# A change to a kernel

A Trainium2 kernel in raw Bass. Each change is traced through the code before it is run; then its result is given, and at the end why.

## The inputs

The reference program's inputs, by name, type and shape:

~~~text
x: float32 [8, 256, 256]
ctx_1024: float32 [8, 256, 256]
mask_Bx1xSxS2_if1: int32 [8, 1, 256, 256]
mask_BxSxS2_if1: int32 [8, 256, 256]
L0_xattn_wq: float32 [256, 256]
L0_xattn_bq: float32 [256]
L0_xattn_wk: float32 [256, 256]
L0_xattn_bk: float32 [256]
L0_xattn_wv: float32 [256, 256]
L0_xattn_bv: float32 [256]
L0_xattn_wo: float32 [256, 256]
L0_xattn_bo: float32 [256]
L0_ffn_W1: float32 [8, 256, 1024]
L0_ffn_b1: float32 [8, 1024]
L0_ffn_W2: float32 [8, 1024, 256]
L0_ffn_b2: float32 [8, 256]
L0_ffn_Wr: float32 [256, 8]
L0_ffn_br: float32 [8]
L1_ffn_w_gate: int32 [768, 256]
L1_ffn_w_up: int32 [768, 256]
L1_ffn_w_down: int32 [256, 768]
L2_xattn_Wq: float32 [256, 256]
L2_xattn_Wkv: float32 [512, 256]
L2_xattn_Wo: float32 [256, 256]
L2_ffn_Wg: float32 [256, 8]
L2_ffn_bg: float32 [8]
L2_ffn_W1: float32 [8, 256, 1024]
L2_ffn_b1: float32 [8, 1024]
L2_ffn_W2: float32 [8, 1024, 256]
L2_ffn_b2: float32 [8, 256]
L3_xattn_Wq: float32 [256, 256]
L3_xattn_bq: float32 [256]
L3_xattn_Wk: float32 [256, 256]
L3_xattn_bk: float32 [256]
L3_xattn_Wv: float32 [256, 256]
L3_xattn_bv: float32 [256]
L3_xattn_Wo: float32 [256, 256]
L3_xattn_bo: float32 [256]
L3_ffn_g_info: float32 [12, 2, 256]
L3_ffn_W_qkv: float32 [256, 768]
L3_ffn_W_proj: float32 [256, 256]
L3_ffn_b_proj: float32 [256]
~~~

## The kernel

This version passes the check below. Parts that the changes do not touch are left out, as marked.

~~~python
from contextlib import ExitStack
import numpy as np
import concourse.bass as bass
from concourse import mybir
F32 = mybir.dt.float32
BF16 = mybir.dt.bfloat16
I32 = mybir.dt.int32
U32 = mybir.dt.uint32
ALU = mybir.AluOpType
ACT = mybir.ActivationFunctionType
AX = mybir.AxisListType
P = 128
B, S, D = 8, 256, 256
TOK = B * S
NT = TOK // P
# ... lines 16 to 18 left out
EPS = 1e-5
# ... lines 20 to 28 left out
class Scope:
    def __init__(self, nc, name):
        self.nc, self.name, self.ctx, self.sems, self.blocks = nc, name, ExitStack(), [], ExitStack()
# ... lines 32 to 45 left out
    def sb(self, name, shape, dt=F32):
        return self.ctx.enter_context(self.nc.sbuf_tensor(f"{self.name}_{name}", shape, dt))
    def ps(self, name, shape, dt=F32):
        return self.ctx.enter_context(self.nc.psum_tensor(f"{self.name}_{name}", shape, dt))
    def sem(self, name):
        self.sems.append(self.ctx.enter_context(self.nc.semaphore(f"{self.name}_{name}")))
# ... lines 52 to 82 stand in the diff
        W = {n: s.sb(n, [P, DC, D]) for n in names}
        Bc = {n: s.sb(n, [P, DC]) for n in ("bq", "bk") if w.get(n) is not None}
        Br = {n: s.sb(n, [P, D]) for n in ("bv", "bo") if w.get(n) is not None}
        xn = s.sb("xn", [P, 2, QT, D])
# ... lines 87 to 120 left out
        if groups is not None:
# ... lines 122 to 130 left out
            m_zero = s.sem("m_zero")
# ... lines 132 to 137 stand in the diff
        psT = [s.ps(f"psT{i}", [P, 2, 2, P]) for i in range(2)]
# ... lines 139 to 144 left out
        w_in, x_norm = s.sem("w_in"), s.sem("x_norm")
# ... lines 146 to 160 left out
        n_w = len(W) + len(Bc) + len(Br) + (2 if rope is not None else 0) + (4 if groups is not None else 0)
# ... lines 162 to 173 left out
        block = s.block()
        @block.sync
        def _(sp):
            for n, t in W.items():
                sp.dma_start(t[:], w[n].rearrange("(c p) n -> p c n", p=P)).then_inc(w_in, 16)
            for n, t in list(Bc.items()) + list(Br.items()):
                sp.dma_start(t[:], w[n]).then_inc(w_in, 16)
            if groups is not None:
                for n, t in (("sel", rg_sel), ("own", rg_own), ("fold", rg_fold), ("one", rg_one)):
                    sp.dma_start(t[:], w[n]).then_inc(w_in, 16)
            if rope is not None:
                sp.dma_start(cosT[:], rope[0]).then_inc(w_in, 16)
                sp.dma_start(sinT[:], rope[1]).then_inc(w_in, 16)
# ... lines 187 to 449 left out
        def _(act):
            def read_q(b, p):
# ... lines 452 to 455 left out
                for c in range(DC):
                    if "bq" in Bc:
                        last = nc.scalar.activation(qf[:, p, c, :], at_q[:, c * S:c * S + S], ACT.Identity,
                                                    bias=bqs[:, c:c + 1], scale=scale)
# ... lines 460 to 489 left out
            def attend(b, p, prev, following):
                if topk is not None and not prev:
                    copy_scores(b, 0, prev)
                for n in range(STEPS):
# ... lines 494 to 507 left out
                    if topk is not None:
                        if n >= 2 or prev:
                            act.wait_ge(picked, STEPS * b + n - 1)
                        for e in range(2):
                            h = h0 + e
                            last = nc.scalar.activation(expd[:, n % 2, e, :], sc_sb[:, n % 4, e, :], ACT.Exp,
                                                        bias=nmax[:, qt, h:h + 1])
# ... lines 515 to 520 left out
                        for e in range(2):
                            h = h0 + e
                            last = nc.scalar.activation(rest[:, n % 2, e, :], left[:, n % 2, e, :], ACT.Exp,
                                                        bias=nmax[:, qt, h:h + 1])
# ... lines 525 to 527 left out
                        for e in range(2):
                            h = h0 + e
                            last = nc.scalar.activation(top_exp[:, e, :], top8[:, n % 2, e, :], ACT.Exp,
                                                        bias=nmax[:, qt, h:h + 1], accum_out=rsum[:, p, qt, h:h + 1])
# ... lines 532 to 535 left out
                    for e in range(2):
                        h = h0 + e
                        last = nc.scalar.activation(prob[:, n % 4, e, :], bank[n % 2][:, e * S:e * S + S], ACT.Exp,
                                                    bias=nmax[:, qt, h:h + 1], accum_out=rsum[:, p, qt, h:h + 1])
                    last.then_inc(exp_done, 1)
                    if groups is not None and n == 5:
# ... lines 542 to 547 stand in the diff
                act.wait_ge(bqs_set, 1)
            read_q(0, 0)
# ... lines 550 to 561 left out
        def _(dve):
# ... lines 563 to 569 left out
            def normalise(b, p, reuse):
                if reuse:
                    dve.wait_ge(xT_ps, b - 1)
                for t in range(QT):
                    last = nc.vector.tensor_scalar(xn[:, p, t, :], x[:, b * QT + t, :], mean[:, bass.ds(b * QT + t, 1)],
                                                   rstd[:, bass.ds(b * QT + t, 1)], ALU.subtract, ALU.mult)
                last.then_inc(x_norm, 1)
# ... lines 577 to 678 left out
            def registers_dve(b, p, n):
# ... lines 680 to 688 left out
                if n == 6:
                    dve.wait_ge(rg_exp, b + 1)
                    nc.vector.reciprocal(rg_inv[:], rg_sum[:]).then_inc(rg_step, 1)
# ... lines 692 to 707 left out
            def invert_sums(b, p, qt):
                dve.wait_ge(exp_done if topk is None else sum_done, STEPS * b + (qt + 1) * PER_QT)
                nc.vector.reciprocal(inv[:], rsum[:, p, qt, :]).then_inc(inv_set, 1)
# ... lines 711 to 719 left out
            def add_out(b, qt):
                dve.wait_ge(out_ps, QT * b + qt + 1)
                xt = x[:, b * QT + qt, :]
                if "bo" in Br:
                    nc.vector.tensor_tensor(obias[:], psX[:, D:2 * D], Br["bo"][:], ALU.add).then_inc(out_b, 1)
# ... lines 725 to 728 left out
            def attend(b, p, pair, prev, following):
                if following:
                    normalise(b + 1, 1 - p, prev)
                for n in range(STEPS):
# ... lines 733 to 754 left out
                    if following and n == 1:
# ... lines 756 to 761 stand in the diff
                nc.vector.tensor_copy(rg_two[:], rg_one[:]).then_inc(rg_mix, 1)
# ... lines 763 to 777 left out
def paired_attention(nc, name, x, ident, rstd, mean, evens, scale, w, o_at, ctxT=None, rope=None, groups=None):
    NQ, LATE = 4 * B, 5
    LAST = NQ + 11
    with Scope(nc, name) as s:
        W = {n: s.sb(n, [P, DC, D]) for n in ("wq", "wk", "wv", "wo")}
# ... lines 783 to 788 stand in the diff
        kvT = s.sb("kvT", [P, 2, DC, S]) if ctxT is not None else xnT
# ... lines 790 to 818 left out
        w_in, bqs_set, nmean_set, x_norm, bo_in, vd_one, nm_zero = (
            s.sem(n) for n in ("w_in", "bqs_set", "nmean_set", "x_norm", "bo_in", "vd_one", "nm_zero"))
# ... lines 821 to 829 left out
        n_w = 4 + len(Bc) + len(Br) + 1 + (2 if rope is not None else 0) + (4 if groups is not None else 0)
# ... lines 831 to 846 left out
        block = s.block()
        @block.sync
        def _(sp):
# ... lines 850 to 864 left out
            for n in ("wq", "wk", "wv"):
                sp.dma_start(W[n][:], w[n].rearrange("(c p) n -> p c n", p=P)).then_inc(w_in, 16)
# ... lines 867 to 869 left out
            sp.dma_start(even[:], evens).then_inc(w_in, 16)
            for n, t in list(Bc.items()) + list(Br.items()):
                sp.dma_start(t[:], w[n]).then_inc(w_in, 16)
            if groups is not None:
                for n, t in (("sel", rg_sel), ("own", rg_own), ("fold", rg_fold), ("one", rg_one)):
                    sp.dma_start(t[:], w[n]).then_inc(w_in, 16)
# ... lines 876 to 895 left out
        def _(pe):
# ... lines 897 to 1008 left out
            pe.wait_ge(w_in, 16 * n_w)
# ... lines 1010 to 1042 left out
                if groups is not None and t == 3 and b < B:
                    register_turns(b)
# ... lines 1045 to 1050 stand in the diff
                    n = b * QT + t
                    last = nc.gpsimd.tensor_scalar(xn[:, b % 2, t, :], x[:, n, :], nmean[:, n:n + 1], rstd[:, n:n + 1],
                                                   ALU.add, ALU.mult)
                last.then_inc(x_norm, 1)
                if "bo" in Br:
                    pool.wait_ge(x_norm, b + 1)
                    nc.gpsimd.tensor_tensor(x[:, b * QT:b * QT + QT, :], x[:, b * QT:b * QT + QT, :],
                                            Br["bo"][:].unsqueeze(1).to_broadcast([P, QT, D]), ALU.add).then_inc(bo_in, 1)
# ... lines 1059 to 1102 left out
            def normalise_out(y):
                b, c = y // 2, y % 2
                pool.wait_ge(inv_set, y + 1)
                if b >= 2 and c == 0:
                    pool.wait_ge(out_ps, b - 1)
# ... lines 1108 to 1118 stand in the diff
            q_parted(0)
# ... lines 1120 to 1132 left out
        def _(act):
# ... lines 1134 to 1141 left out
            def read_q(b):
# ... lines 1143 to 1148 left out
                if "bq" in Bc:
                    for c in range(DC):
                        last = nc.scalar.activation(qf[:, b % 2, c, :], src[:, c, :], ACT.Identity, bias=bqs[:, c:c + 1], scale=scale)
# ... lines 1152 to 1154 left out
            def read_k(b):
# ... lines 1156 to 1161 left out
                if "bk" in Bc:
                    for c in range(DC):
                        last = nc.scalar.activation(kf[:, b % 2, c, :], src[:, c, :], ACT.Identity, bias=Bc["bk"][:, c:c + 1], scale=1.0)
# ... lines 1165 to 1179 left out
            def register_exp(b):
                act.wait_ge(rg_max, b + 1)
                if b:
# ... lines 1183 to 1188 stand in the diff
                act.wait_ge(bqs_set, 1)
# ... lines 1190 to 1209 left out
        def _(dve):
            swap = [i ^ 1 for i in range(32)]
            def read_v(b):
# ... lines 1213 to 1219 left out
                if "bv" in Br:
                    for t in range(QT):
                        last = nc.vector.tensor_tensor(dst[:, t], src[:, t], Br["bv"][:].rearrange("p (h d) -> p h d", d=DK), ALU.add)
# ... lines 1223 to 1249 left out
            def invert(y):
# ... lines 1251 to 1253 left out
                nc.vector.reciprocal(rinv[:, y % 2, :], osum[:, y % 2, 1, :]).then_inc(inv_set, 1)
            def add_out(b):
# ... lines 1256 to 1258 left out
                else:
                    dve.wait_ge(x_norm, b + 1)
# ... lines 1261 to 1275 left out
            def register_probs(b):
# ... lines 1277 to 1279 left out
                nc.vector.reciprocal(rg_inv[:], rg_sum[:]).then_inc(rg_inv_set, 1)
# ... lines 1281 to 1305 left out
            def register_mix(b):
                dve.wait_ge(o_set, 2 * (b + 1))
# ... lines 1308 to 1313 stand in the diff
            dve.wait_ge(vd_one, 1)
            dve.wait_ge(w_in, 16 * n_w)
# ... lines 1316 to 1362 left out
class Counted:
    def __init__(self, sem):
        self.sem, self.base = sem, 0
def moe(nc, dma, name, k_top, x, ident, rstd, mean, c, wr, br, table, slots_x, slots_y):
# ... lines 1367 to 1369 left out
    with Scope(nc, name) as o:
        slot = o.sb("slot", [P, KT], U32)
        gate = o.sb("gate", [P, k_top, NT])
        widx = o.sb("widx", [P, NB], U32)
# ... lines 1374 to 1379 stand in the diff
            ex = s.sb("ex", [P, NT, E])
# ... lines 1381 to 1398 left out
            w_in, zero_set, zeroed, x_norm, t_done, t_read, l_done = (
                s.sem(n) for n in ("w_in", "zero_set", "zeroed", "x_norm", "t_done", "t_read", "l_done"))
# ... lines 1401 to 1406 left out
            def _(sp):
                sp.dma_start(wr_sb[:], wr.rearrange("(c p) e -> p c e", p=P)).then_inc(w_in, 16)
                sp.dma_start(br_sb[:], br).then_inc(w_in, 16)
                sp.wait_ge(zero_set, 1)
                for j in range(M):
                    sp.dma_start(slots_x[j * 2 * P:(j + 1) * 2 * P, :].rearrange("(p r) d -> p (r d)", r=2), zero[:])\
                        .then_inc(zeroed, 16)
                sp.dma_start(slots_x[2 * M * P:NB * P, :], zero[:, 0:D]).then_inc(zeroed, 16)
            @block.tensor
            def _(pe):
                pe.wait_ge(w_in, 32)
                for t in range(NT + 1):
                    if t < NT:
                        pe.wait_ge(x_norm, t + 1)
                        if t >= 2:
                            pe.wait_ge(t_read, t - 1)
                        for c_ in range(DC):
                            mm = nc.tensor.transpose(psT[t % 2][:, c_ * P:c_ * P + P], xn[:, t, c_ * P:c_ * P + P], ident[:])
                        mm.then_inc(t_done, 1)
                    if t >= 1:
                        u = t - 1
                        pe.wait_ge(t_read, u + 1)
                        for c_ in range(DC):
                            mm = nc.tensor.matmul(psL[:, u * E:u * E + E], xT[:, u % 2, c_, :], wr_sb[:, c_, :],
                                                  start=(c_ == 0), stop=(c_ == DC - 1))
                        mm.then_inc(l_done, 1)
                pe.wait_ge(hot_done, 1)
                hot_rows = hot[:].rearrange("p k t e -> p (k t e)")
                nc.tensor.matmul(psR[:, 0:KT * E], c["before"][:], hot_rows, start=True, stop=True)
                nc.tensor.matmul(psR[:, 256:256 + KT * E], c["ones"][:], hot_rows, start=True, stop=True)\
                    .then_inc(ranked, 1)
            @block.scalar
            def _(act):
                def read_t(t, k, again):
                    act.wait_ge(t_done, t + 1)
                    if again:
# ... lines 1443 to 1448 stand in the diff
                    for k in range(2):
                        read_t(i * 2 + k, k, True)
                act.wait_ge(exp_in, 1)
                if k_top == 1:
                    nc.scalar.activation(ex[:], lg2[:], ACT.Exp).then_inc(exp_out, 1)
                else:
                    nc.scalar.activation(ex[:, :, 0], lg2[:, :, 0], ACT.Exp).then_inc(exp_out, 1)
            @block.gpsimd
            def _(pool):
                pool.wait_ge(slot_done, 1)
                pool.wait_ge(x_norm, NT)
                pool.wait_ge(zeroed, 16 * (M + 1))
                for k in range(k_top):
                    for t in range(NT):
                        pool.indirect_dma_start(
                            out=slots_x, out_offset=bass.IndirectOffsetOnAxis(ap=slot[:, k * NT + t:k * NT + t + 1], axis=0),
                            in_=xn[:, t, :], in_offset=None).then_inc(scattered.sem, 16)
                pool.wait_ge(scattered.sem, scattered.base + 16 * KT)
            @block.vector
            def _(dve):
                n_steps = [0]
                def then(ins):
                    n_steps[0] += 1
# ... lines 1472 to 1480 stand in the diff
                for t in range(NT):
# ... lines 1482 to 1486 left out
                if k_top == 1:
                    nc.vector.tensor_tensor(lg2[:], lg[:], top[:, :, 0:1].to_broadcast([P, NT, E]),
                                            ALU.subtract).then_inc(exp_in, 1)
                else:
                    nc.vector.tensor_tensor(lg2[:, :, 0], top[:, :, 1], top[:, :, 0], ALU.subtract).then_inc(exp_in, 1)
# ... lines 1492 to 1500 left out
                if k_top == 1:
                    then(nc.vector.tensor_reduce(gsum[:], ex[:], AX.X, ALU.add))
                    then(nc.vector.reciprocal(gate[:, 0, :], gsum[:]))
                else:
                    then(nc.vector.tensor_scalar(gsum[:], ex[:, :, 0], 1.0, None, ALU.add))
                    then(nc.vector.reciprocal(gate[:, 0, :], gsum[:]))
# ... lines 1507 to 1516 left out
                then(nc.vector.tensor_tensor(first[:], nb_end[:], nb[:], ALU.subtract))
                then(nc.vector.tensor_scalar(first[:], first[:], float(P), None, ALU.mult))
                then(nc.vector.tensor_tensor(pos[:], incl[:], tot[:].rearrange("p n e -> p e n"), ALU.subtract))
# ... lines 1520 to 1535 left out
        with Scope(nc, f"{name}_ffn") as s:
# ... lines 1537 to 1545 left out
            idx_set, t_done, t_read, h_done, g_done, y_ps, y_done = (
                s.sem(n) for n in ("idx_set", "t_done", "t_read", "h_done", "g_done", "y_ps", "y_done"))
# ... lines 1548 to 1583 left out
            def _(sp):
                def load(j, p, again):
                    if again:
                        sp.wait_ge(t_done, j - 1)
                    sp.dma_start(xs[:, p, :], slots_x[bass.ds(j * P, P), :]).then_inc(x_in[p], 16)
                def store(j, p):
                    sp.wait_ge(y_done, j + 1)
                    sp.dma_start(slots_y[bass.ds(j * P, P), :], y[:, p, :]).then_inc(y_out[p], 16)
                load(0, 0, False)
                load(1, 1, False)
                load(2, 0, True)
                with sp.Fori(0, M - 1) as i:
                    for k in range(2):
                        load(i * 2 + k + 3, 1 - k, True)
                        store(i * 2 + k, k)
                for j in range(NB - 3, NB):
                    store(j, j % 2)
                sp.wait_ge(y_out[0], 16 * (M + 1))
                sp.wait_ge(y_out[1], 16 * M)
# ... lines 1603 to 1652 left out
            def _(act):
                def gelu(j, p, again):
                    if again:
                        act.wait_ge(y_ps, j - 1)
                    for f in range(FC):
                        if f % 4 == 0:
                            act.wait_ge(h_done, 2 * j + f // 4 + 1)
                        nc.scalar.activation(hT[:, p, f, :], psH[2 * p + f // 4][:, f % 4, :], ACT.Gelu,
                                             bias=wt1[:, p, ROW_B1 + f:ROW_B1 + f + 1]).then_inc(g_done, 1)
                gelu(0, 0, False)
                gelu(1, 1, False)
                with act.Fori(1, M) as i:
                    for k in range(2):
                        gelu(i * 2 + k, k, True)
                gelu(NB - 1, 0, True)
            @block.vector
            def _(dve):
                def read_t(j, p, again):
                    dve.wait_ge(t_done, j + 1)
# ... lines 1672 to 1698 left out
        with Scope(nc, f"{name}_back") as s:
# ... lines 1700 to 1704 left out
            def _(pool):
                for t in range(NT):
                    for k in range(k_top):
                        n = k * NT + t
                        pool.indirect_dma_start(out=yb[:, n, :], out_offset=None, in_=slots_y,
                                                in_offset=bass.IndirectOffsetOnAxis(ap=slot[:, n:n + 1], axis=0))\
                            .then_inc(back[t].sem, 16)
            @block.vector
            def _(dve):
                for k in range(k_top):
                    for t in range(NT):
                        if k == 0:
                            dve.wait_ge(back[t].sem, back[t].base + 16 * k_top)
                        else:
                            dve.wait_ge(added, t + 1)
                        nc.vector.scalar_tensor_tensor(out=x[:, t, :], in0=yb[:, k * NT + t, :], scalar=gate[:, k, t:t + 1],
                                                       in1=x[:, t, :], op0=ALU.mult, op1=ALU.add).then_inc(added, 1)
# ... lines 1722 to 1729 left out
def alignment(nc, x, ident, rstd, mean, consts, ctx, ctxT, dist):
    with Scope(nc, "dtw") as s:
# ... lines 1732 to 1737 stand in the diff
        bb = s.sb("bb", [P, 2, S])
# ... lines 1739 to 1751 left out
        du, side, on = d, (xn, xsq), xm2
# ... lines 1753 to 1757 left out
        ends_ps = psE[:, 0:2 * QT * B].rearrange("p (k q b) -> p k q b", k=2, q=QT)
# ... lines 1759 to 1766 stand in the diff
        col_set = s.sem("col_set")
# ... lines 1768 to 1771 left out
        block = s.block()
        @block.sync
        def _(sp):
            def load(b):
                if b >= 4:
                    sp.wait_ge(d_ps, b - 3)
# ... lines 1778 to 1785 left out
            for b in range(B):
                if b >= 1 and b + 3 < B:
                    load(b + 3)
                sp.wait_ge(dd_done, b + 1)
# ... lines 1790 to 1800 left out
        def _(pe):
            def turn(b):
                pe.wait_ge(x_norm, b + 1)
                if b >= 2:
                    pe.wait_ge(m2_done, b - 1)
                    pe.wait_ge(sq_done, b - 1)
# ... lines 1807 to 1810 left out
                mm.then_inc(t_done, 1)
            def distances(b):
                pe.wait_ge(a_in[b % 4], 16 * (b // 4 + 1))
                pe.wait_ge(m2_done, b + 1)
                if b >= 2:
                    pe.wait_ge(d2_done, b - 1)
# ... lines 1817 to 1820 left out
                mm.then_inc(d_ps, 1)
                pe.wait_ge(sq_done, b + 1)
                if b >= 2:
                    pe.wait_ge(b_read, b - 1)
# ... lines 1825 to 1827 left out
                mm.then_inc(b_ps, 1)
# ... lines 1829 to 1855 left out
            for b in range(B):
# ... lines 1857 to 1862 left out
                                              ctx_sb[:, b * QT + q, :], start=(q == 0), stop=(q == QT - 1))
# ... lines 1864 to 1872 stand in the diff
                    n = b * QT + t
                    ins = nc.gpsimd.tensor_scalar(xn[:, b % 2, t, :], x[:, n, :], nmean[:, n:n + 1], rstd[:, n:n + 1],
                                                  ALU.add, ALU.mult)
                ins.then_inc(x_norm, 1)
                if b == 1:
                    nc.gpsimd.memset(d[:], 0.0).then_inc(pad_set, 1)
                if b == 3:
                    nc.gpsimd.memset(r[:], BIG).then_inc(corner, 1)
            pool.wait_ge(corner, 1)
            nc.gpsimd.memset(r[0:B, 0, 1:2], 0.0).then_inc(corner, 1)
            for t in (left, dg, uz):
                nc.gpsimd.memset(t[:, :, 0:1], 0.0).then_inc(col_set, 1)
            nc.gpsimd.memset(v[:, :, 0:1], 0.0).then_inc(col_set, 1)
            nc.gpsimd.memset(entry[:, CH - 1:CH], TOP - S + 0.5).then_inc(col_set, 1)
        @block.scalar
        def _(act):
            def squares(b):
                act.wait_ge(t_done, b + 1)
                act.wait_ge(m2_done, b + 1)
                if b >= 2:
                    act.wait_ge(b_ps, b - 1)
                nc.scalar.activation(xsq[:, b % 2, :, :].rearrange("p c n -> p (c n)"), psT[b % 2][:], ACT.Square)\
                    .then_inc(sq_done, 1)
            def row_norms(b):
                act.wait_ge(b_ps, b + 1)
                if b >= 2:
                    act.wait_ge(d2_done, b - 1)
                nc.scalar.activation(bb[:, b % 2, :], psB[b % 2][:, 0:S], ACT.Copy).then_inc(b_read, 1)
            def roots(b):
                act.wait_ge(d2_done, b + 1)
# ... lines 1903 to 1908 stand in the diff
                if b < B:
                    for t in range(QT):
                        n = b * QT + t
                        if n >= 2:
                            act.wait_ge(aa_done, n - 1)
                        nc.scalar.activation(junk[:, n % 2, :], ctx_sb[:, n, :], ACT.Square,
                                             accum_out=aa[:, n:n + 1]).then_inc(aa_done, 1)
# ... lines 1916 to 1918 left out
                if b:
                    roots(b - 1)
            act.wait_ge(corner, 2)
            for t in range(LAG, SLOTS):
                act.wait_ge(moved, t - LAG + 1)
                nc.scalar.activation(r[:, 0, 2 + t:3 + t], psS[t % 2][:, 0:1], ACT.Identity,
                                     bias=consts["outside"][:, 0:1], scale=1.0).then_inc(passed, 1)
            act.wait_ge(e_read, 1)
            for b in range(B):
                if b >= 2:
                    act.wait_ge(laid, b - 1)
                for q in range(QT):
                    for k, sign in enumerate((-4.0, 4.0)):
                        ins = nc.scalar.activation(side[k][:, b % 2, q, :], consts["down"][:], ACT.Relu, bias=ends[:, k, q, b:b + 1],
# ... lines 1933 to 1935 left out
        def _(dve):
            def minus_two(b):
                dve.wait_ge(t_done, b + 1)
                if b >= 2:
                    dve.wait_ge(d_ps, b - 1)
                nc.vector.tensor_scalar(xm2[:, b % 2, :, :].rearrange("p c n -> p (c n)"), psT[b % 2][:], -2.0, None,
                                        ALU.mult).then_inc(m2_done, 1)
            def squared(b):
                dve.wait_ge(d_ps, b + 1)
                dve.wait_ge(b_read, b + 1)
                dve.wait_ge(aa_done, QT * (b + 1))
                if b >= 2:
                    dve.wait_ge(dd_out[b % 2], 16 * (b // 2))
                for t in range(QT):
                    n = b * QT + t
# ... lines 1951 to 1956 stand in the diff
                    minus_two(b + 1)
# ... lines 1958 to 1973 left out
            done = [0]
            def then(ins):
                done[0] += 1
                ins.then_inc(chain, 1)
                dve.wait_ge(chain, done[0])
# ... lines 1979 to 1998 left out
            nc.vector.tensor_tensor(dv[:], exits[:, 1:], exits[:, 0:SLOTS], ALU.subtract).then_inc(row_set, 1)
# ... lines 2000 to 2037 left out
def gated_ffn(nc, name, x, ident, rstd, mean, w_gate, w_up, w_down):
    with Scope(nc, name) as s:
        raw = {n: s.sb(f"raw_{n}", sh, I32) for n, sh in (("g", [P, DC, HID]), ("u", [P, DC, HID]), ("d", [P, HC, D]))}
# ... lines 2041 to 2046 stand in the diff
        w_in = [s.sem(f"w_in{n}") for n in "gud"]
        w_set, x_norm, t_done, t_read, gu_done, silu_done, h_done, y_ps, x_done = (
            s.sem(n) for n in ("w_set", "x_norm", "t_done", "t_read", "gu_done", "silu_done", "h_done", "y_ps", "x_done"))
# ... lines 2050 to 2052 left out
        block = s.block()
        @block.sync
        def _(sp):
            for q, (n, src) in enumerate((("g", w_gate), ("u", w_up), ("d", w_down))):
                sp.dma_start(raw[n][:], src.rearrange("(c p) n -> p c n", p=P)).then_inc(w_in[q], 16)
        @block.tensor
        def _(pe):
            def up(b, p, again):
                pe.wait_ge(x_norm, b + 1)
                pe.wait_ge(t_read, b)
                for c in range(DC):
                    for t in range(QT):
                        mm = nc.tensor.transpose(psT[:, c * S + t * P:c * S + t * P + P], xn[:, p, t, c * P:c * P + P], ident[:])
                mm.then_inc(t_done, 1)
# ... lines 2067 to 2100 left out
        def _(act):
            def silu(b, p, again):
                for q in range(G):
                    k = par(b, p, q)
                    act.wait_ge(gu_done, G * b + q + 1)
# ... lines 2106 to 2111 stand in the diff
                for k in range(2):
                    silu(i * 2 + k, k, True)
        @block.vector
        def _(dve):
            def normalise(b, p, again):
                if again:
                    dve.wait_ge(t_done, b - 1)
                for t in range(QT):
                    ins = nc.vector.tensor_scalar(xn[:, p, t, :], x[:, b * QT + t, :], mean[:, bass.ds(b * QT + t, 1)],
                                                  rstd[:, bass.ds(b * QT + t, 1)], ALU.subtract, ALU.mult)
                ins.then_inc(x_norm, 1)
            def hidden(b, p, again):
                dve.wait_ge(t_done, b + 1)
# ... lines 2125 to 2134 left out
            def add(b):
# ... lines 2136 to 2143 stand in the diff
                nc.vector.tensor_scalar(W[n][:].rearrange("p c n -> p (c n)"), raw[n][:].rearrange("p c n -> p (c n)"),
# ... lines 2145 to 2162 left out
def find_groups(nc, name, x, ident, rstd, mean, wq, qg, regs, flags):
    with Scope(nc, name) as s:
        wq_sb, g_sb, reg = s.sb("wq", [P, DC, D]), s.sb("g", [P, H, DK]), s.sb("reg", [P, NT])
        xn, xT = s.sb("xn", [P, 2, D]), s.sb("xT", [P, 2, DC, P])
# ... lines 2167 to 2171 left out
        sim, t1 = s.sb("sim", [P, NT]), s.sb("t1", [P, NT])
# ... lines 2173 to 2178 stand in the diff
        (w_in, x_norm, t_done, t_read, q_ps, q_read, step, g_in, g_out, n_in, n_out, e_in, e_out, c_done, f_done, r_done,
         stored) = (s.sem(n) for n in ("w_in", "x_norm", "t_done", "t_read", "q_ps", "q_read", "step", "g_in", "g_out",
                                       "n_in", "n_out", "e_in", "e_out", "c_done", "f_done", "r_done", "stored"))
        block = s.block()
        @block.sync
        def _(sp):
            sp.dma_start(wq_sb[:], wq.rearrange("(c p) n -> p c n", p=P)).then_inc(w_in, 16)
            sp.dma_start(g_sb[:], qg.rearrange("p (h d) -> p h d", h=H)).then_inc(w_in, 16)
            sp.dma_start(reg[:], regs).then_inc(w_in, 16)
            sp.wait_ge(r_done, 1)
            sp.dma_start(flags.rearrange("f (t p) -> (f t) p", p=P), rows[:]).then_inc(stored, 16)
            sp.wait_ge(stored, 16)
        @block.tensor
        def _(pe):
            pe.wait_ge(w_in, 48)
            def tile(t, k, again):
                pe.wait_ge(x_norm, t + 1)
                if again:
                    pe.wait_ge(t_read, t - 1)
                for c in range(DC):
                    mm = nc.tensor.transpose(psT[k][:, c * P:c * P + P], xn[:, k, c * P:c * P + P], ident[:])
                mm.then_inc(t_done, 1)
                pe.wait_ge(t_read, t + 1)
                if again:
                    pe.wait_ge(q_read, t - 1)
                for c in range(DC):
                    mm = nc.tensor.matmul(psQ[k][:, 0:D], xT[:, k, c, :], wq_sb[:, c, :], start=(c == 0), stop=(c == DC - 1))
                mm.then_inc(q_ps, 1)
            tile(0, 0, False)
            tile(1, 1, False)
            with pe.Fori(1, NT // 2) as i:
                for k in range(2):
                    tile(i * 2 + k, k, True)
            pe.wait_ge(c_done, 1)
# ... lines 2213 to 2218 stand in the diff
                for k in range(2):
                    act.wait_ge(q_ps, i * 2 + k + 1)
                    nc.scalar.activation(q[:, i * 2 + k, :], psQ[k][:, 0:D], ACT.Copy).then_inc(q_read, 1)
            act.wait_ge(n_in, 1)
            nc.scalar.activation(root[:], n2[:], ACT.Sqrt).then_inc(n_out, 1)
        @block.gpsimd
        def _(pool):
            pool.wait_ge(e_in, 1)
            nc.gpsimd.partition_all_reduce(ends_all[:], ends[:], P, bass.bass_isa.ReduceOp.max).then_inc(e_out, 1)
        @block.vector
        def _(dve):
            n = [0]
            def then(ins):
# ... lines 2232 to 2237 stand in the diff
            dve.wait_ge(g_out, 1)
            then(nc.vector.reciprocal(gr[:], gs[:]))
            then(nc.vector.tensor_tensor(gq[:], g_sb[:], gr[:].unsqueeze(2).to_broadcast([P, H, DK]), ALU.mult))
            def tile(t, k, again):
                if again:
                    dve.wait_ge(t_done, t - 1)
                nc.vector.tensor_scalar(xn[:, k, :], x[:, t, :], mean[:, bass.ds(t, 1)], rstd[:, bass.ds(t, 1)],
                                        ALU.subtract, ALU.mult).then_inc(x_norm, 1)
                dve.wait_ge(t_done, t + 1)
# ... lines 2247 to 2265 left out
            then(nc.vector.reciprocal(root[:], root[:]))
# ... lines 2267 to 2276 left out
            then(nc.vector.reciprocal(inv[:], span[:]))
# ... lines 2278 to 2282 left out
            then(nc.vector.tensor_tensor(t1[:], col[:, 0, :], reg[:], ALU.subtract))
# ... lines 2284 to 2286 left out
def program(nc, t, out):
    with Scope(nc, "all") as s:
        x = s.sb("x", [P, NT, D])
        ident = s.sb("ident", [P, P])
        rstd, mean = s.sb("rstd", [P, NT]), s.sb("mean", [P, NT])
        parts_at = nc.dram_tensor("parts_at", (2, 2, 3, D, S), BF16, kind="Internal").ap()
        consts = {"before": s.sb("before", [P, P]), "ones": s.sb("ones", [P, P]), "iota": s.sb("iota", [P, S]),
                  "lane": s.sb("lane", [P, 1]), "down": s.sb("down", [P, S]), "shift": s.sb("shift", [P, P]),
                  "outside": s.sb("outside", [P, 1]), "chunk_of": s.sb("chunk_of", [P, P]), "chunk_is": s.sb("chunk_is", [P, CH]),
                  "batch_of": s.sb("batch_of", [P, B]), "batch_rows": s.sb("batch_rows", [B, P])}
# ... lines 2297 to 2302 left out
        with Scope(nc, "start") as s0:
# ... lines 2304 to 2306 left out
            def _(sp):
                sp.dma_start(x[:], t["x"].rearrange("b (t p) d -> p (b t) d", p=P)).then_inc(loaded, 16)
                sp.dma_start(ident[:], t["c_ident"]).then_inc(loaded, 16)
                for n, a in consts.items():
                    sp.dma_start(a[:], t[f"c_{n}"]).then_inc(loaded, 16)
# ... lines 2312 to 2339 stand in the diff
        w.update({k: t[f"c_rg_{k}"] for k in ("sel", "own", "fold", "one")})
        paired_attention(nc, "l3f", x, ident, rstd, mean, t["c_even"], DK ** -0.5, w, o_at, groups=flags)
        with Scope(nc, "end") as s1:
# ... lines 2343 to 2345 left out
            def _(sp):
                sp.dma_start(out.rearrange("b (t p) d -> p (b t) d", p=P), x[:]).then_inc(stored, 16)
                sp.wait_ge(stored, 16)
# ... lines 2349 to 2432 left out
~~~

## The check

Each version is built for the chip and then run in the instruction-level simulator with its race detector on. The run must end, and the outputs must be finite and agree with the reference within bounds. A version can fail by a data race, a semaphore race, a deadlock, NaN or inf, wrong values, a read of memory that it has not written, or a refusal by the build. The simulator fills memory that was never written with NaN and refuses most reads of bytes that still belong to an earlier tile.

## Change 1, to the kernel above

~~~diff
--- before.py
+++ after.py
@@ -52,31 +52,37 @@
         return self.sems[-1]
     def block(self):
         return self.blocks.enter_context(self.nc.Block())
-def layernorm_stats(nc, x, rstd, mean, name):
-    with Scope(nc, f"{name}_ln") as s:
-        st = s.sb("st", [P, NT, 6])
-        mv = s.sb("mv", [P, NT, 2])
-        std = s.sb("std", [P, NT])
-        epst = s.sb("eps", [P, 1])
-        eps_set, stats, moments, rooted, done = (s.sem(n) for n in ("eps_set", "stats", "moments", "rooted", "done"))
-        block = s.block()
-        @block.vector
-        def _(dve):
-            nc.vector.memset(epst[:], EPS).then_inc(eps_set, 1)
-            for t in range(NT):
-                nc.vector.bn_stats(st[:, t, :], x[:, t, :]).then_inc(stats, 1)
-            dve.wait_ge(stats, NT)
-            for t in range(NT):
-                nc.vector.bn_aggr(mv[:, t, :], st[:, t, :]).then_inc(moments, 1)
-            dve.wait_ge(moments, NT)
-            nc.vector.tensor_copy(mean[:], mv[:, :, 0])
-            dve.wait_ge(rooted, 1)
-            nc.vector.reciprocal(rstd[:], std[:]).then_inc(done, 1)
-        @block.scalar
-        def _(act):
-            act.wait_ge(eps_set, 1)
-            act.wait_ge(moments, NT)
-            nc.scalar.activation(std[:], mv[:, :, 1], ACT.Sqrt, bias=epst[:, 0:1]).then_inc(rooted, 1)
+class RowStats:
+    FIRST = 4
+    def __init__(self, s, nc, x, rstd, mean, negative=False):
+        self.nc, self.x, self.rstd, self.mean, self.negative = nc, x, rstd, mean, negative
+        self.st, self.mv, self.std = s.sb("ln_st", [P, NT, 6]), s.sb("ln_mv", [P, NT, 2]), s.sb("ln_std", [P, NT])
+        self.epst, self.warm = s.sb("ln_eps", [P, 1]), s.sb("ln_warm", [P, 1])
+        self.eps_set, self.stats_set, self.moments_set, self.rooted, self.done = (
+            s.sem(f"ln_{n}") for n in ("eps_set", "stats_set", "moments_set", "rooted", "done"))
+    def tiles(self, g):
+        return ((0, self.FIRST), (self.FIRST, NT))[g]
+    def moments(self, dve, g):
+        nc, (a, z) = self.nc, self.tiles(g)
+        if g == 0:
+            nc.vector.memset(self.epst[:], EPS).then_inc(self.eps_set, 1)
+        for t in range(a, z):
+            nc.vector.bn_stats(self.st[:, t, :], self.x[:, t, :]).then_inc(self.stats_set, 1)
+        dve.wait_ge(self.stats_set, z)
+        for t in range(a, z):
+            nc.vector.bn_aggr(self.mv[:, t, :], self.st[:, t, :]).then_inc(self.moments_set, 1)
+        dve.wait_ge(self.moments_set, z)
+        nc.vector.tensor_scalar(self.mean[:, a:z], self.mv[:, a:z, 0], -1.0 if self.negative else 1.0, None, ALU.mult)
+        dve.wait_ge(self.rooted, g + 1)
+        nc.vector.reciprocal(self.rstd[:, a:z], self.std[:, a:z]).then_inc(self.done, 1)
+    def roots(self, act):
+        nc = self.nc
+        act.wait_ge(self.eps_set, 1)
+        nc.scalar.activation(self.warm[:], self.epst[:], ACT.Sqrt)
+        for g in range(2):
+            a, z = self.tiles(g)
+            act.wait_ge(self.moments_set, z)
+            nc.scalar.activation(self.std[:, a:z], self.mv[:, a:z, 1], ACT.Sqrt, bias=self.epst[:, 0:1]).then_inc(self.rooted, 1)
 def attention(nc, name, x, ident, rstd, mean, scale, w, parts_at, ctxT=None, rope=None, topk=None, groups=None):
     with Scope(nc, name) as s:
         names = ["wq", "wk", "wv", "wo"] + (["wq_swap", "wk_swap"] if rope is not None else [])
@@ -132,6 +138,7 @@
             (rg_step, rg_set, rg_sc, rg_max, rg_exp, rg_prob, rg_tr, rg_read, rg_pv, rg_cut, rg_sum_ps, rg_mix) = (
                 s.sem(n) for n in ("rg_step", "rg_set", "rg_sc", "rg_max", "rg_exp", "rg_prob", "rg_tr", "rg_read",
                                    "rg_pv", "rg_cut", "rg_sum_ps", "rg_mix"))
+        stats = RowStats(s, nc, x, rstd, mean)
         bqs = s.sb("bqs", [P, DC]) if "bq" in Bc else None
         obias = s.sb("obias", [P, D]) if "bo" in Br else None
         bank = [s.ps(f"bank{g}", [P, 512]) for g in range(4)]
@@ -542,6 +549,7 @@
                         act.wait_ge(rg_max, b + 1)
                         nc.scalar.activation(rg_e[:], psX[0:RG, 0:S], ACT.Exp, bias=rg_nmax[:, 0:1],
                                              accum_out=rg_sum[:, 0:1]).then_inc(rg_exp, 1)
+            stats.roots(act)
             if "bq" in Bc:
                 act.wait_ge(w_in, 16 * n_w)
                 nc.scalar.activation(bqs[:], Bc["bq"][:], ACT.Copy, scale=scale).then_inc(bqs_set, 1)
@@ -756,6 +764,9 @@
                         read_mask(b + 1, 1 - p, pair + p)
                     if following and n - 1 in made_at:
                         read_product(b + 1, 1 - p, made[made_at.index(n - 1)], prev)
+            stats.moments(dve, 0)
+            stats.moments(dve, 1)
+            dve.wait_ge(stats.done, 2)
             dve.wait_ge(w_in, 16 * n_w)
             dve.wait_ge(vp_zero, 2)
             if groups is not None:
@@ -783,6 +794,7 @@
         Bc = {n: s.sb(n, [P, DC]) for n in ("bq", "bk") if w.get(n) is not None}
         Br = {n: s.sb(n, [P, D]) for n in ("bv", "bo") if w.get(n) is not None}
         nmean = s.sb("nmean", [P, NT])
+        stats = RowStats(s, nc, x, rstd, nmean, negative=True) if groups is None else None
         even = s.sb("even", [P, 4])
         xn = s.sb("xn", [P, 2, QT, D])
         xnT = s.sb("xnT", [P, 2, DC, S])
@@ -1045,6 +1057,8 @@
         @block.gpsimd
         def _(pool):
             def normalise(b):
+                if stats is not None and b in (0, 2):
+                    pool.wait_ge(stats.done, 1 if b < 2 else 2)
                 if b >= 2:
                     pool.wait_ge(xT_ps, b - 1)
                 for t in range(QT):
@@ -1108,11 +1122,14 @@
                 nc.gpsimd.tensor_tensor(oT[:, b % 2, c, :], osum[:, y % 2, 0, :], rinv[:, y % 2, :], ALU.mult).then_inc(o_set, 1)
             if groups is not None:
                 nc.gpsimd.memset(mrow[:, 0, :, :].rearrange("p e n -> p (e n)"), 0.0).then_inc(m_zero, 1)
-            nc.gpsimd.tensor_scalar(nmean[:], mean[:], -1.0, 0.0, ALU.mult, ALU.add).then_inc(nmean_set, 1)
-            pool.wait_ge(nmean_set, 1)
-            pool.wait_ge(w_in, 16 * n_w)
+            if stats is None:
+                nc.gpsimd.tensor_scalar(nmean[:], mean[:], -1.0, 0.0, ALU.mult, ALU.add).then_inc(nmean_set, 1)
+                pool.wait_ge(nmean_set, 1)
+            if "bo" in Br:
+                pool.wait_ge(w_in, 16 * n_w)
             normalise(0)
             normalise(1)
+            pool.wait_ge(w_in, 16 * n_w)
             nc.gpsimd.memset(nm[:].rearrange("p b q c n -> p (b q c n)"), 0.0).then_inc(nm_zero, 1)
             if groups is not None:
                 pool.wait_ge(m_in, 16 * 17)
@@ -1183,6 +1200,8 @@
                     act.wait_ge(rg_prob, b)
                 nc.scalar.activation(rg_e[:], bank_of("rs", b)[0:RG, 0, :], ACT.Exp, bias=rg_nmax[:, 0:1],
                                      accum_out=rg_sum[:, 0:1]).then_inc(rg_exp, 1)
+            if stats is not None:
+                stats.roots(act)
             act.wait_ge(w_in, 16 * n_w)
             if "bq" in Bc:
                 nc.scalar.activation(bqs[:], Bc["bq"][:], ACT.Copy, scale=scale).then_inc(bqs_set, 1)
@@ -1308,6 +1327,9 @@
                 dve.wait_ge(rg_half, b + 1)
                 nc.vector.scalar_tensor_tensor(out=oT[:, b % 2, :, 0:REG], in0=oT[:, b % 2, :, 0:REG], scalar=0.5, in1=rg_x[:, b % 3, :, :],
                                                op0=ALU.mult, op1=ALU.add).then_inc(oT_done, 1)
+            if stats is not None:
+                stats.moments(dve, 0)
+                stats.moments(dve, 1)
             if groups is not None:
                 nc.vector.memset(mrow[:, 1, :, :].rearrange("p e n -> p (e n)"), 0.0).then_inc(m_zero, 1)
             nc.vector.memset(vd[:].rearrange("p b k h m -> p (b k h m)"), 1.0).then_inc(vd_one, 1)
@@ -1374,6 +1396,7 @@
         with Scope(nc, f"{name}_route") as s:
             wr_sb, br_sb = s.sb("wr", [P, DC, E]), s.sb("br", [P, E])
             zero = s.sb("zero", [P, 2 * D])
+            stats = RowStats(s, nc, x, rstd, mean)
             xn = s.sb("xn", [P, NT, D])
             xT = s.sb("xT", [P, 2, DC, P])
             lg = s.sb("lg", [P, NT, E])
@@ -1443,6 +1466,7 @@
                         act.wait_ge(l_done, t - 1)
                     nc.scalar.activation(xT[:, k, :, :].rearrange("p c n -> p (c n)"), psT[k][:, 0:D], ACT.Copy)\
                         .then_inc(t_read, 1)
+                stats.roots(act)
                 read_t(0, 0, False)
                 read_t(1, 1, False)
                 with act.Fori(1, NT // 2) as i:
@@ -1472,9 +1496,12 @@
                     ins.then_inc(step, 1)
                     dve.wait_ge(step, n_steps[0])
                 nc.vector.memset(zero[:], 0.0).then_inc(zero_set, 1)
-                for t in range(NT):
-                    nc.vector.tensor_scalar(xn[:, t, :], x[:, t, :], mean[:, t:t + 1], rstd[:, t:t + 1],
-                                            ALU.subtract, ALU.mult).then_inc(x_norm, 1)
+                for g in range(2):
+                    stats.moments(dve, g)
+                    dve.wait_ge(stats.done, g + 1)
+                    for t in range(*stats.tiles(g)):
+                        nc.vector.tensor_scalar(xn[:, t, :], x[:, t, :], mean[:, t:t + 1], rstd[:, t:t + 1],
+                                                ALU.subtract, ALU.mult).then_inc(x_norm, 1)
                 dve.wait_ge(l_done, NT)
                 then(nc.vector.tensor_tensor(lg[:], psL[:, 0:NT * E].rearrange("p (t e) -> p t e", e=E),
                                              br_sb[:].unsqueeze(1).to_broadcast([P, NT, E]), ALU.add))
@@ -1732,6 +1759,7 @@
         ctx_sb = s.sb("ctx", [P, NT, D])
         aa = s.sb("aa", [P, NT])
         nmean = s.sb("nmean", [P, NT])
+        stats = RowStats(s, nc, x, rstd, nmean, negative=True)
         xn = s.sb("xn", [P, 2, QT, D])
         xm2, xsq = s.sb("xm2", [P, 2, DC, S]), s.sb("xsq", [P, 2, DC, S])
         aT = s.sb("aT", [P, 4, DC, S])
@@ -1759,8 +1787,8 @@
         ctx_in, tab_in = s.sem("ctx_in"), s.sem("tab_in")
         a_in, dd_out = [s.sem(f"a_in{p}") for p in range(4)], [s.sem(f"dd_out{p}") for p in range(2)]
         d_first, d_second = [s.sem(f"d_first{k}") for k in range(KB)], s.sem("d_second")
-        nmean_set, x_norm, t_done, m2_done, sq_done, b_ps, b_read, d_ps, d2_done, cut, dd_done, aa_done = (
-            s.sem(n) for n in ("nmean_set", "x_norm", "t_done", "m2_done", "sq_done", "b_ps", "b_read", "d_ps",
+        x_norm, t_done, m2_done, sq_done, b_ps, b_read, d_ps, d2_done, cut, dd_done, aa_done = (
+            s.sem(n) for n in ("x_norm", "t_done", "m2_done", "sq_done", "b_ps", "b_read", "d_ps",
                                "d2_done", "cut", "dd_done", "aa_done"))
         corner, pad_set, near_set, step, moved, passed = (
             s.sem(n) for n in ("corner", "pad_set", "near_set", "step", "moved", "passed"))
@@ -1864,9 +1892,9 @@
                 mm.then_inc(spread, 1)
         @block.gpsimd
         def _(pool):
-            nc.gpsimd.tensor_scalar(nmean[:], mean[:], -1.0, 0.0, ALU.mult, ALU.add).then_inc(nmean_set, 1)
-            pool.wait_ge(nmean_set, 1)
             for b in range(B):
+                if b in (0, 2):
+                    pool.wait_ge(stats.done, 1 if b < 2 else 2)
                 if b >= 2:
                     pool.wait_ge(t_done, b - 1)
                 for t in range(QT):
@@ -1903,6 +1931,7 @@
                 nc.scalar.activation(d2[:, b % 2, :, :], d2[:, b % 2, :, :], ACT.Relu).then_inc(cut, 1)
                 act.wait_ge(cut, b + 1)
                 nc.scalar.activation(d2[:, b % 2, :, :], d2[:, b % 2, :, :], ACT.Sqrt).then_inc(dd_done, 1)
+            stats.roots(act)
             squares(0)
             act.wait_ge(ctx_in, 16)
             for b in range(B + 1):
@@ -1951,6 +1980,8 @@
                     ins = nc.vector.scalar_tensor_tensor(out=d2[:, b % 2, t, :], in0=psD[b % 2][:, t, :], scalar=aa[:, n:n + 1],
                                                          in1=bb[:, b % 2, :], op0=ALU.add, op1=ALU.add)
                 ins.then_inc(d2_done, 1)
+            stats.moments(dve, 0)
+            stats.moments(dve, 1)
             minus_two(0)
             for b in range(B):
                 if b + 1 < B:
@@ -2041,6 +2072,7 @@
         W = {n: s.sb(f"w_{n}", list(t.shape)) for n, t in raw.items()}
         xn, xnT = s.sb("xn", [P, 2, QT, D]), s.sb("xnT", [P, 2, DC, S])
         act_g = s.sb("act_g", [P, 2, 2 * S])
+        stats = RowStats(s, nc, x, rstd, mean)
         hT = s.sb("hT", [P, 2, HC, S])
         psT, psY = s.ps("psT", [P, 512]), s.ps("psY", [P, QT, D])
         psG, psU = [s.ps(f"psG{i}", [P, 512]) for i in range(2)], [s.ps(f"psU{i}", [P, 512]) for i in range(2)]
@@ -2106,6 +2138,7 @@
                     if again or q >= 2:
                         act.wait_ge(h_done, G * b + q - 1)
                     nc.scalar.activation(act_g[:, k, :], psG[k][:], ACT.Silu).then_inc(silu_done, 1)
+            stats.roots(act)
             silu(0, 0, False)
             silu(1, 1, True)
             with act.Fori(1, B // 2) as i:
@@ -2136,8 +2169,12 @@
                 dve.wait_ge(y_ps, b + 1)
                 nc.vector.tensor_tensor(x[:, bass.ds(b * QT, QT), :], psY[:], x[:, bass.ds(b * QT, QT), :], ALU.add)\
                     .then_inc(x_done, 1)
+            stats.moments(dve, 0)
+            dve.wait_ge(stats.done, 1)
             normalise(0, 0, False)
             normalise(1, 1, False)
+            stats.moments(dve, 1)
+            dve.wait_ge(stats.done, 2)
             for q, n in enumerate("gud"):
                 dve.wait_ge(w_in[q], 16)
                 k_ = W[n].shape[1] * W[n].shape[2]
@@ -2173,6 +2210,7 @@
         ends, ends_all = s.sb("ends", [P, 2]), s.sb("ends_all", [P, 2])
         span, inv = s.sb("span", [P, 1]), s.sb("inv", [P, 1])
         col = s.sb("col", [P, 4, NT])
+        stats = RowStats(s, nc, x, rstd, mean)
         rows = s.sb("rows", [4 * NT, P])
         psT, psQ = [s.ps(f"psT{i}", [P, 512]) for i in range(2)], [s.ps(f"psQ{i}", [P, 512]) for i in range(2)]
         psF = s.ps("psF", [P, P])
@@ -2213,6 +2251,7 @@
             nc.tensor.transpose(psF[0:4 * NT, :], col[:].rearrange("p f t -> p (f t)"), ident[:]).then_inc(f_done, 1)
         @block.scalar
         def _(act):
+            stats.roots(act)
             act.wait_ge(g_in, 1)
             nc.scalar.activation(gs[:], gn[:], ACT.Sqrt).then_inc(g_out, 1)
             with act.Fori(0, NT // 2) as i:
@@ -2232,6 +2271,9 @@
                 n[0] += 1
                 ins.then_inc(step, 1)
                 dve.wait_ge(step, n[0])
+            stats.moments(dve, 0)
+            stats.moments(dve, 1)
+            dve.wait_ge(stats.done, 2)
             dve.wait_ge(w_in, 48)
             then(nc.vector.tensor_tensor(g2[:], g_sb[:], g_sb[:], ALU.mult))
             nc.vector.tensor_reduce(gn[:], g2[:], AX.X, ALU.add).then_inc(g_in, 1)
@@ -2312,28 +2354,20 @@
                 sp.wait_ge(loaded, 32 + 16 * len(consts))
         def weights(pre, names):
             return {k: t[f"{pre}{n}"] for k, n in names.items()}
-        layernorm_stats(nc, x, rstd, mean, "l0a")
         o_at = nc.dram_tensor("o_at", (2 * B, P, 2 * S), F32, kind="Internal").ap()
         paired_attention(nc, "l0a", x, ident, rstd, mean, t["c_even"], DK ** -0.5,
                          weights("L0_", {k: k for k in ("wq", "wk", "wv", "wo", "bq", "bk", "bv", "bo")}), o_at, ctxT=t["ctxT"])
-        layernorm_stats(nc, x, rstd, mean, "l0f")
         moe(nc, dma, "l0f", 1, x, ident, rstd, mean, consts, t["L0_wr"], t["L0_br"], (t["L0_table1"], t["L0_table2"]), slots_x, slots_y)
-        layernorm_stats(nc, x, rstd, mean, "l1a")
         dist = nc.dram_tensor("dist", (B, S, S), F32, kind="Internal").ap()
         alignment(nc, x, ident, rstd, mean, {**consts, "down_at": t["c_down_at"]}, t["ctx"], t["ctxT"], dist)
-        layernorm_stats(nc, x, rstd, mean, "l1f")
         gated_ffn(nc, "l1f", x, ident, rstd, mean, t["L1_gate"], t["L1_up"], t["L1_down"])
-        layernorm_stats(nc, x, rstd, mean, "l2a")
         paired_attention(nc, "l2a", x, ident, rstd, mean, t["c_even"], 1.0,
                          weights("L2_", {k: k for k in ("wq", "wk", "wv", "wo")}), o_at, ctxT=t["ctxT"],
                          rope=(t["c_cos"], t["c_sin"]))
-        layernorm_stats(nc, x, rstd, mean, "l2f")
         moe(nc, dma, "l2f", 2, x, ident, rstd, mean, consts, t["L2_wr"], t["L2_br"], (t["L2_table1"], t["L2_table2"]), slots_x, slots_y)
-        layernorm_stats(nc, x, rstd, mean, "l3a")
         attention(nc, "l3a", x, ident, rstd, mean, DK ** -0.5,
                   weights("L3_", {k: k for k in ("wq", "wk", "wv", "wo", "bq", "bk", "bv", "bo")}), parts_at, ctxT=t["ctxT"],
                   topk=t["mask"])
-        layernorm_stats(nc, x, rstd, mean, "l3f")
         flags = nc.dram_tensor("flags", (4, TOK), F32, kind="Internal").ap()
         find_groups(nc, "l3g", x, ident, rstd, mean, t["L3f_wq"], t["L3f_guide"], t["c_reg"], flags)
         w = weights("L3f_", {k: k for k in ("wq", "wk", "wv", "wo", "bo")})
~~~

### Trace

1. The hunks in order.
- `layernorm_stats` goes; `RowStats` arrives: buffers `ln_st`, `ln_mv`, `ln_std`, `ln_eps`, `ln_warm`, five semaphores, tile groups 0..4 and 4..16.
- `attention`: builds `stats`; ACT runs `stats.roots(act)` first; DVE runs both `moments`, then waits `stats.done` 2.
- `paired_attention`: `stats` writes `nmean` only when `groups is None`; Pool `normalise` waits `stats.done`; the `nmean` op becomes conditional; the early `w_in` wait is kept only with `bo`, and a wait is added after `normalise(1)`; ACT and DVE get their calls.
- `moe`: route scope gets `stats`; `xn` is made per group.
- `alignment`: `stats` writes `nmean`; semaphore `nmean_set` goes; Pool waits `stats.done` at b = 0 and 2.
- `gated_ffn`: group 0, two `normalise` calls, group 1.
- `find_groups`: `stats` on `mean`, both groups first.
- `program`: eight `layernorm_stats` calls go.

2. Class names. Methods are `tiles`, `moments`, `roots`; attributes are `moments_set`, `stats_set`, `rooted`, `done`. No attribute shadows a method. `s.sem` returns `self.sems[-1]`, so the tuple holds semaphores. Tensor names carry the scope name, and each scope builds at most one `RowStats`.

3. Counts in `moments`. g = 0: `eps_set` reaches 1; `bn_stats` for t = 0..3 takes `stats_set` to 4, and the wait is z = 4. `bn_aggr` takes `moments_set` to 4, wait 4. A middle trip, t = 9 in g = 1, adds one to each. The last, t = 15, brings both to 16, and the waits ask 16. `rooted` is raised by ACT to 1, then 2; DVE asks g + 1. `done` ends at 2. Each semaphore has one incrementing engine, and its increments are in that engine's order, so no wait can be met by a mix of sources.

4. Can ACT and DVE lock? ACT: `wait_ge(self.eps_set, 1)`, warm Sqrt, wait 4, root, wait 16, root. DVE reaches 4 without ACT, stops at `rooted` 1, which ACT's first root gives, then goes to 16. The cycle closes only if DVE, between the groups, waits on something ACT makes after `roots`. That is tested per caller.

5. Reads in `roots`. `epst` is written by the memset that raises `eps_set`. `mv[:, 0:4, 1]` is complete at `moments_set` 4; DVE may then write `mv[:, 4:16]`, which is other bytes. `warm` is written once and read by nobody. `std[:, 0:4]` is read by the reciprocal after `rooted` 1, while ACT's next write goes to `std[:, 4:16]`. Those slices never meet.

6. The `mean` write carries no increment; is it visible when `done` rises? It precedes the reciprocal on VectorE, whose queue the Trainium skill gives as strict FIFO. The skill also warns that DRAIN alone does not make a same-engine read safe; here every reader in the scope that computes the statistics waits on `done`, incremented on completion of the later reciprocal, and that op lies between as well. The kernel's `last.then_inc(x_norm, 1)` has the same shape: the last of several writes signals. The order rests on that FIFO.

7. Operand legality. `tensor_scalar(..., None, ALU.mult)` has an immediate, one SBUF input and an SBUF fp32 output; `mv[:, a:z, 0]` is an element stride of 2 from partition 0. The Sqrt bias is a [P,1] pointer. All start in quadrant 0, so the skill's differing-quadrant hang does not arise.

8. `attention` (l3a). DVE: both groups, `wait_ge(stats.done, 2)`, then `w_in`. Between groups nothing else waits. ACT: `roots`, then `bqs`. `normalise` on DVE reads `mean` and `rstd` later. Nothing in the printed lines has another engine read them earlier.

9. `paired_attention` with stats (l0a, l2a). Pool at b = 0 waits `done` 1. QT = 2, so b = 0 reads tiles 0, 1 and b = 1 tiles 2, 3: all in group 0. At b = 2, tiles 4, 5, the wait is 2. The last, b = 7, reads 14, 15, covered by that wait on the same queue.

10. Does the `bo` add change `x` under the statistics? l0a has `bo`: Pool writes `x[:, 0:2]` and `x[:, 2:4]` in `normalise(0)` and `(1)` while DVE may be running `bn_stats` on tiles 4..15. Disjoint tiles, and tiles 0..3 were read before `done` 1. `normalise(2)` writes 4, 5 only after `done` 2, which follows every `bn_stats`. So the residual bias does not enter the statistics, and no race remains. `add_out` on DVE comes after both groups in program order and behind `bo_in` or `x_norm`.

11. `Br["bo"]` on Pool: `if "bo" in Br: pool.wait_ge(w_in, 16 * n_w)` stands before `normalise(0)`. In l2a there is no `bo`, so the first two trips need no weight. The later wait precedes the `nm` memset, as before. SP's printed weight loads do not wait on Pool; lines 850 to 864 and 867 to 869 are not shown.

12. `nmean` under each caller. l0a and l2a: DVE writes -mean. l3f: `stats is None`, so Pool's old op reads `mean` and waits `nmean_set`. Who writes `mean` and `rstd` now? `find_groups` directly before, on the same `x`, with `negative=False`; its printed lines write no `x`, and no call lies between. Positive mean, then negated: the sign is right. In l3f `normalise` skips the wait by `stats is not None`, and `roots`/`moments` are guarded alike.

13. `moe`. DVE: memset `zero`, g = 0 moments, done 1, `xn` 0..3, g = 1, done 2, `xn` 4..15; `x_norm` ends at 16. PE at t = 2 wants `t_read` 1, which ACT makes only after `roots`; DVE between groups waits on nothing from PE, so ACT gets 16 moments and proceeds. The `l_done` wait comes after. No cycle.

14. `alignment`. Pool b = 0, 1 use tiles 0..3 after `done` 1, b = 2 waits 2. Its `t_done` waits depend on PE `turn(0)`, with no ACT product for the first two turns. DVE finishes both groups before `minus_two(0)`; ACT does `roots` before `squares(0)`. No printed line still waits on the removed `nmean_set`; unseen lines stay open.

15. `gated_ffn`. Between groups DVE runs `normalise(0, 0, False)` and `(1, 1, False)`: tiles 0..3, no wait as `again` is false. Then group 1, `done` 2. `add` writes `x` only later. PE `up(1)` wants `t_read` 1, made later by DVE, but DVE does not wait on PE until after group 1. It moves on.

16. `find_groups`. ACT `roots` precedes `g_in`; DVE does both groups before raising `g_in`. Inside the loops `tile` reads `mean` after `done` 2.

17. Space: 384 + 128 + 64 + 4 + 4 = 584 bytes per partition per scope before padding; totals cannot be formed from the printed lines. PSUM is untouched. Five semaphores more per scope; their total is not visible either.

18. Weighing. No ordering hole, cycle or unwritten read was found. The riskiest new access is Pool's in-place `bo` add on `x` beside DVE's `bn_stats`; `pool.wait_ge(stats.done, 1 if b < 2 else 2)` with FIRST = 4 closes it. What remains is unseen lines and resource totals. The forecast is that the version should pass.

Verdict before the run: it passes the check (chance of passing: 86 in 100).

### Result

The version passed the check. It also gave the right result on a Trainium2 chip.

## Why change 1 passed

A near version deadlocked:

~~~text
DeadlockException: Deadlock detected!
simulate(): machine quiescent with 31 timeline(s) still parked — deadlock:
  core 0 I-3805: parked on SemWait { wait: SyncWait { sync_type: semaphore, id: 239, ant_name: Some("dtw_dd_done"), wait_mode: sem_ge_imm, wait_value: Some(1), wait_reg: None }, receive_overhead_ns: 0 }
  core 0 I-3866: parked on SemWait { wait: SyncWait { sync_type: semaphore, id: 230, ant_name: Some("dtw_x_norm"), wait_mode: sem_ge_imm, wait_value: Some(1), wait_reg: None }, receive_overhead_ns: 29 }
[cut]
~~~

From that version to this one:

~~~diff
--- before.py
+++ after.py
@@ -1981,4 +1981,6 @@
                                                          in1=bb[:, b % 2, :], op0=ALU.add, op1=ALU.add)
                 ins.then_inc(d2_done, 1)
+            stats.moments(dve, 0)
+            stats.moments(dve, 1)
             minus_two(0)
             for b in range(B):
~~~

One place that breaks is `alignment`. There the change removes Pool's own `nc.gpsimd.tensor_scalar(nmean[:], mean[:], -1.0, 0.0, ...)`, so `nmean`, `rstd` and `stats.done` come only from `RowStats.moments`, issued on VectorE. The lines that keep it right are `stats.moments(dve, 0)` and `stats.moments(dve, 1)` before `minus_two(0)`.

The near version lacks exactly those two lines. Nothing then raises `stats.done`, so Pool parks at `pool.wait_ge(stats.done, 1 if b < 2 else 2)` and never raises `x_norm`. The message shows `dtw_x_norm` awaited at 1, likely `pe.wait_ge(x_norm, b + 1)` in `turn` at b = 0, and `dtw_dd_done` awaited at 1, likely `sp.wait_ge(dd_done, b + 1)`. By the code, ScalarE would park too, on `eps_set`, and VectorE on `t_done`; the cut message does not print those.

With the lines present, VectorE and ScalarE alternate: `moments_set` 4, `rooted` 1, `moments_set` 16, `rooted` 2. `done` reaches 1, then 2. Before `minus_two(0)` VectorE waits on no other engine than ScalarE, through `rooted`, and ScalarE's `roots` waits only on what VectorE has issued by then. The rule comes from the code: a `wait_ge` for a value above what the semaphore holds needs an issued increment. The two printed waits and the pass with the lines restored fit it.

The trace in hindsight. The forecast was right. Step 14 decided it: "DVE finishes both groups before `minus_two(0)`", with step 3's counts and step 4's alternation. Recounted: waits at 4 and 16, `done` 1 and 2, tiles 0..3 for b = 0 and 1, 584 bytes, eight removed calls. Step 17's "Five semaphores more per scope" is not true of every scope: `alignment` gains four net, since `nmean_set` goes, and l3f builds no `RowStats`. Step 4's "only if" is too narrow: a VectorE wait before group 0 on something ScalarE makes after `roots` would also lock, though no printed caller has one. Step 13 names t = 2 for `t_read` 1; PE already asks it at t = 1, where `pe.wait_ge(t_read, u + 1)` has u = 0, and the conclusion stands. Step 4 also weighs only a cycle, not a caller that omits `moments`, which is the near version's fault; step 14 covers it. Steps 10, 11, 14, 15 and 17 leaned partly on left-out lines. The pass settles the open doubts about space, semaphore count and unseen waits; the chip run gave the right result.

To carry over. When a shared statistics step is split into calls on several engines inside each caller, check in every caller that the engine raising each semaphore really issues its call, and does so before it waits on anything that depends on it.
